# A change to a kernel

A Trainium2 kernel in raw Bass. Each change is traced through the code before it is run; then its result is given, and at the end why.

## The inputs

From the reference program:

~~~python
kernel_name = 'mk_macaron_d1_jaxref_r8_ab15b7'
~~~

The reference program's inputs, by name, type and shape:

~~~text
L0_attn_x: float32 [32, 256, 128]
L0_attn_Wqkv: float32 [384, 128]
L0_attn_bqkv: float32 [384]
L0_attn_Wout: float32 [128, 128]
L0_attn_bout: float32 [128]
L0_attn_proj: float32 [16, 8, 64]
L0_ffn_W1: float32 [128, 512]
L0_ffn_b1: float32 [512]
L0_ffn_W2: float32 [512, 128]
L0_ffn_b2: float32 [128]
L0_ffn_ln_gamma: float32 [128]
L0_ffn_ln_beta: float32 [128]
L0_ffn_Wr: float32 [128, 8]
L0_ffn_br: float32 [8]
~~~

## The kernel

This version passes the check below. Parts that the changes do not touch are left out, as marked.

~~~python
import math
from contextlib import ExitStack
import concourse.bass as bass
from concourse import mybir
F32 = mybir.dt.float32
F16 = mybir.dt.float16
F32R = mybir.dt.float32r
I32 = mybir.dt.int32
ALU = mybir.AluOpType
ACT = mybir.ActivationFunctionType
AX_X = mybir.AxisListType.X
P = 128
# ... lines 13 to 16 left out
class Steps:
    def __init__(self, eng, sem, before):
        self.eng, self.sem, self.before, self.n = eng, sem, before, 0
    def __call__(self, ins):
        self.n += 1
        ins.then_inc(self.sem, 1)
        self.eng.wait_ge(self.sem, self.before + self.n)
def changed(n):
    return max(1, int(n * SPARSITY / 2))
def macaron_kernel(nc, x_in, Wqkv, bqkv, Wout, bout, proj, W1, b1, W2, b2, gamma, beta, Wr, br, out):
    B, S, C = x_in.shape
    H, D, M = proj.shape
    FF = W1.shape[1]
    E = Wr.shape[1]
    G = B * S // P
    SUB = 4
    T = SUB * P
    NT = G // SUB
    NSEQ = T // S
    FC = FF // P
    K2 = 2 * FC
    PAIRS = H // 2
    HG = 4
    GROUPS = H // HG
    SETS = GROUPS // 2
    COPIES = P // (HG * D)
# ... lines 43 to 49 left out
    with ExitStack() as ctx:
        def sb(name, shape, dt=F32):
            return ctx.enter_context(nc.sbuf_tensor(name, shape, dt))
        def bank(name):
            return ctx.enter_context(nc.psum_tensor(name, [P, 512], F32))
        def sem(name):
            return ctx.enter_context(nc.semaphore(name))
# ... lines 57 to 60 left out
        w2 = [sb("w2_clean", [P, FC, P]), sb("w2_perturbed", [P, FC, P])]
        b1c = [sb("b1_clean", [P, FC]), sb("b1_perturbed", [P, FC])]
        b2c = [sb("b2_clean", [P, 1]), sb("b2_perturbed", [P, 1])]
# ... lines 64 to 80 left out
        w1h = [sb("w1h_clean", [P, FC, P], F32R), sb("w1h_perturbed", [P, FC, P], F32R)]
        w1l = [sb("w1l_clean", [P, FC, P], F32R), sb("w1l_perturbed", [P, FC, P], F32R)]
# ... lines 83 to 87 left out
        ab1 = sb("abs_b1", [P, FC])
        ab2 = sb("abs_b2", [P, 1])
        b_scaled = sb("b_scaled", [P, FC])
# ... lines 91 to 99 left out
        n_less = sb("n_less", [P, FC + 1])
        n_more = sb("n_more", [P, FC + 1])
# ... lines 102 to 105 left out
        eps_tile = sb("eps_tile", [P, SUB])
        spare = sb("spare", [P, 1])
        gelu_warm = sb("gelu_warm", [P, 1])
# ... lines 109 to 111 left out
        zeros = sb("zeros", [P, SUB])
# ... lines 113 to 116 left out
        xnTh = sb("xnTh", [P, T], F32R)
        xnTl = sb("xnTl", [P, T], F32R)
# ... lines 119 to 134 left out
        hid, yT = qf, kf[0:2]
        with ExitStack() as first_ffn:
            xnT_all = first_ffn.enter_context(nc.sbuf_tensor("xnT_all", [P, NT, T], F32))
            ytok_all = first_ffn.enter_context(nc.sbuf_tensor("ytok_all", [P, NT, SUB, C], F32))
            def fsb(name, shape, dt=F32):
                return first_ffn.enter_context(nc.sbuf_tensor(name, shape, dt))
            z_all = fsb("z_all", [P, G, E])
            zmax_all = fsb("zmax_all", [P, G])
            ez_all = fsb("ez_all", [P, G, E])
            rstd2_all = fsb("rstd2_all", [P, G])
# ... lines 145 to 148 left out
            with ExitStack() as search:
                def ssb(name, shape, dt=F32):
                    return search.enter_context(nc.sbuf_tensor(name, shape, dt))
                below = [ssb(f"below{g}", [P, 2, FF], F16) for g in range(2)]
                compared = ssb("compared", [P, 2, 2, FF], F16)
                ab1_row = ssb("abs_b1_row", [P, FF])
                ab2_row = ssb("abs_b2_row", [P, C])
                mag_w1 = ssb("abs_w1", [P, FF])
                scaled_w1 = ssb("scaled_w1", [P, FF])
                proj_copies = ssb("proj_copies", [P, H * M], F32R)
# ... lines 159 to 171 stand in the diff
        qk_stack = sb("qk_stack", [P, 2, GROUPS, T], F32R)
        aw = [sb(f"aw{i}", [P, NSEQ, 2, 2, AW]) for i in range(2)]
        ctxT = [sb(f"ctxT{i}", [P, T]) for i in range(2)]
        ctxv = sb("ctxv", [P, T])
        den = sb("den", [P, T])
# ... lines 177 to 181 left out
        bk = [bank(f"bank{i}") for i in range(8)]
        X_BANK = bk[7]
# ... lines 184 to 187 left out
        Y_BANK = [bk[3], bk[4]]
        YTOK_BANK = bk[5]
        L_BANK = bk[6]
        DIAG_BANK = [[bk[2], bk[3]], [bk[0], bk[1]]]
        CROSS_BANK = [bk[4], bk[5]]
# ... lines 193 to 199 stand in the diff
        w_loaded = sem("w_loaded")
        cols_loaded = sem("cols_loaded")
        late_loaded = sem("late_loaded")
# ... lines 203 to 241 left out
        proj_placed = sem("proj_placed")
        b_ready = sem("b_ready")
        z_normed = sem("z_normed")
        exp_ready = sem("exp_ready")
# ... lines 246 to 253 stand in the diff
        rstd2_ready = sem("rstd2_ready")
        logT_psum = sem("logT_psum")
        logT_ready = sem("logT_ready")
# ... lines 257 to 260 left out
        z_all_step = sem("z_all_step")
# ... lines 262 to 264 left out
        again_step = sem("again_step")
        xnT_split_again = sem("xnT_split_again")
        bias_step = sem("bias_step")
# ... lines 268 to 271 left out
        hid_psum = sem("hid_psum")
        hid_ready = sem("hid_ready")
        hid_used = sem("hid_used")
        y_ready = sem("y_ready")
        ytok_psum = sem("ytok_psum")
        y_added = sem("y_added")
        qk_psum = sem("qk_psum")
        qk_high_ready = sem("qk_high_ready")
        qk_low_ready = sem("qk_low_ready")
        stacked = [sem(f"stacked{g}") for g in range(GROUPS)]
        feat_psum = sem("feat_psum")
        feat_ready = sem("feat_ready")
        key_ready = sem("key_ready")
        shift_step = sem("shift_step")
        shift_ready = sem("shift_ready")
        v_psum = sem("v_psum")
        v_ready = sem("v_ready")
# ... lines 289 to 382 left out
        def _(act):
# ... lines 384 to 395 left out
            def ffn_body(t, n, first=False, last=False):
                for k in range(K2):
# ... lines 398 to 403 left out
                    nc.scalar.activation(hid[k % 4][:, :], H_BANK[k % 3][:, :], ACT.Gelu_apprx_tanh,
                                         bias=b1c[e][:, c:c + 1]).then_inc(hid_ready, 1)
# ... lines 406 to 408 left out
                    if k == 2 and not first:
                        act.wait_ge(hid_used, K2 * t)
                        nc.scalar.activation(yT[1][:, :], Y_BANK[1][:, :], ACT.Identity,
                                             bias=b2c[1][:, 0:1]).then_inc(y_ready, 1)
                    if k == 6:
                        act.wait_ge(hid_used, K2 * t + FC)
                        nc.scalar.activation(yT[0][:, :], Y_BANK[0][:, :], ACT.Identity,
                                             bias=b2c[0][:, 0:1]).then_inc(y_ready, 1)
# ... lines 417 to 421 left out
                if last:
                    act.wait_ge(hid_used, K2 * (t + 1))
                    nc.scalar.activation(yT[1][:, :], Y_BANK[1][:, :], ACT.Identity,
                                         bias=b2c[1][:, 0:1]).then_inc(y_ready, 1)
# ... lines 426 to 431 left out
            def gelu(e, q, k):
                act.wait_ge(hid_psum, q + k + 1)
                if e == 1 or not isinstance(q, int):
                    act.wait_ge(hid_used, q + k - 3)
                nc.scalar.activation(hid[k][:, :], (PH_BANK[k] if e else H_BANK[k % 2])[:, :], ACT.Gelu_apprx_tanh,
                                     bias=b1c[e][:, k:k + 1]).then_inc(hid_ready, 1)
            def clean_body(t, first, last):
                if first:
                    cnt_copy(0, 1)
                gelu(0, FC * t, 0)
                gelu(0, FC * t, 1)
                if first:
                    act.wait_ge(setup_psum, 1)
                    nc.scalar.copy(wv_t[:, :].rearrange("p (y o c) -> p y o c", y=2, o=SETS),
                                   TOK_BANK[:, 0:P].rearrange("p (o y c) -> p y o c", y=2, o=SETS)).then_inc(setup_copied, 1)
                    nc.scalar.copy(wout_t[:, :], TOK_BANK[:, P:2 * P]).then_inc(setup_copied, 1)
                    qk_cols = TOK_BANK[:, 2 * P:4 * P].rearrange("p (a o) -> p a o", a=2)
                    nc.scalar.copy(wqk_h[:, :, :], qk_cols).then_inc(setup_copied, 1)
                    nc.scalar.copy(wqk_t[:, :, :], qk_cols).then_inc(setup_copied, 1)
                act.wait_ge(logT_psum, t + 1)
                nc.scalar.copy(logT[:, :], L_BANK[:, 0:P]).then_inc(logT_ready, 1)
                if not last:
                    cnt_copy(2 * t + 1, 0)
                if not first:
                    ytok_keep(t - 1)
                gelu(0, FC * t, 2)
                act.wait_ge(z_psum, t + 1)
                nc.scalar.copy(z_all[:, bass.ds(t * SUB, SUB), :],
                               L_BANK[:, P:2 * P].rearrange("p (g w) -> p g w", g=SUB)[:, :, 0:E]).then_inc(z_raw_ready, 1)
                if not last:
                    cnt_copy(2 * t + 1, 1)
                gelu(0, FC * t, 3)
                if not last:
                    cnt_copy(2 * t + 2, 0)
                    act.wait_ge(xnT_kept, t + 1)
                    act.wait_ge(xnT_psum, t + 2)
                    nc.scalar.copy(xnTh[:, :], X_BANK[:, :]).then_inc(xnTh_step, 1)
                    xnT_copy(t + 1)
# ... lines 470 to 490 stand in the diff
                if to_last == 1:
# ... lines 492 to 506 stand in the diff
                    act.wait_ge(feat_psum, 4 * (GROUPS * i + g) + 2 * (a + 1))
                    if y == 0 and not (first and g < 2):
                        act.wait_ge(cross_psum, 2 * (GROUPS * i + g - 1))
                    if first and g == 0 and a == 1:
                        act.wait_ge(ytok_psum, 2 * NT)
                    nc.scalar.activation(dst[2 * (g % 2) + y][:, :], src[y][:, :], ACT.Relu).then_inc(feat_ready, 1)
            def normalise(n, tile):
                act.wait_ge(shift_ready, n - NT - 1)
                act.wait_ge(xnT_psum, n)
                for g in range(SUB):
                    last = nc.scalar.activation(xn[:, g, :], x[:, bass.ds(tile * SUB + g, 1), :], ACT.Identity,
                                                bias=shift[:, g:g + 1], scale=rstd[:, g:g + 1])
                last.then_inc(xn_ready, 1)
# ... lines 520 to 526 left out
            def qk_high(i, a, src=X_BANK):
                act.wait_ge(qk_psum, 2 * i + a + 1)
                if not (isinstance(i, int) and i == 0):
                    for g in range(GROUPS):
                        act.wait_ge(stacked[g], 16 * COPIES * i)
                nc.scalar.activation(qk_part[0][:, a, :], src[:, :], ACT.Identity,
                                     bias=bqk_sb[:, a:a + 1]).then_inc(qk_high_ready, 1)
            def ctx_copy(i, o, first=False):
# ... lines 535 to 539 left out
                nc.scalar.activation(ctxT[o][:, :], C_BANK[:, :], ACT.Identity,
                                     bias=delta_col[:, 0:1]).then_inc(ctxT_ready, 1)
# ... lines 542 to 567 left out
            nc.scalar.copy(xnTh[:, :], X_BANK[:, :]).then_inc(xnTh_step, 1)
            xnT_copy(0)
            act.wait_ge(b_loaded, 16 * N_B)
            clean_body(0, True, False)
            with act.Fori(1, NT - 1) as i:
                clean_body(i, False, False)
# ... lines 574 to 589 stand in the diff
            attn_body(1, 4, second=True)
            with act.Fori(2, NT - 2) as i:
# ... lines 592 to 599 left out
        def _(pool):
            nc.gpsimd.memset(minus_half[:, :], -0.5).then_inc(const_step, 1)
            nc.gpsimd.memset(eps_tile[:, :], EPS).then_inc(const_step, 1)
# ... lines 603 to 670 left out
            def split_w2(e):
                nc.gpsimd.tensor_copy(w2h[e][:, :, :], w2[e][:, :, :]).then_inc(w2_rounded, 1)
                pool.wait_ge(w2_rounded, e + 1)
                nc.gpsimd.tensor_tensor(w2l[e][:, :, :], w2[e][:, :, :], w2h[e][:, :, :].bitcast(F32),
                                        ALU.subtract).then_inc(w2_split, 1)
            def bout_add(i):
                xt = x[:, bass.ds(i * SUB, SUB), :]
                nc.gpsimd.tensor_tensor(xt, xt, bout_rows[:, :].unsqueeze(1).to_broadcast([P, SUB, C]),
                                        ALU.add).then_inc(bout_added, 1)
            def rows_low(n, high, low):
                pool.wait_ge(xnT_ready, n + 1)
                pool.wait_ge(xnTh_step, n + 1)
                nc.gpsimd.tensor_tensor(low[:, :], xnT[:, :], high[:, :].bitcast(F32),
# ... lines 684 to 690 stand in the diff
                pool.wait_ge(den_step, SUB * (i + 1))
                if not first:
                    pool.wait_ge(attn_psum, i)
                nc.gpsimd.tensor_tensor(ctxnT[:, :], ctxv[:, :], rden[:, :], ALU.mult).then_inc(ctxn_ready, 1)
            def attn_body(i, first=False, second=False, before_last=False, last=False):
# ... lines 696 to 706 left out
            nc.gpsimd.tensor_copy(w1h[0][:, :, :], w1[0][:, :, :]).then_inc(w1h_ready, 1)
            rstd_pow(0)
            pool.wait_ge(w1h_ready, 1)
            nc.gpsimd.tensor_tensor(w1l[0][:, :, :], w1[0][:, :, :], w1h[0][:, :, :].bitcast(F32),
                                    ALU.subtract).then_inc(clean_ready, 1)
# ... lines 712 to 719 left out
            def clean_body(t):
                rstd_pow(t + 1)
                second_norm(t + 1, t + 1, rstd2_all[:, bass.ds((t + 1) * SUB, SUB)])
                clean_low(t + 1)
                keep_xnT(t + 1)
# ... lines 725 to 751 left out
            clean_body(8)
            pool.wait_ge(proj_rounded, 1)
            nc.gpsimd.tensor_tensor(proj_copies[:, :], proj_copies[:, :].bitcast(F32), proj_parts[:, :].bitcast(F32),
                                    ALU.subtract).then_inc(feat_w_ready, 1)
            clean_body(9)
# ... lines 757 to 768 stand in the diff
                step(nc.gpsimd.tensor_tensor(t_, t_, s_, ALU.add))
                step(nc.gpsimd.tensor_scalar(s_, clean[:, :], SCALE, None, ALU.mult))
# ... lines 771 to 814 stand in the diff
            attn_body(2)
            pool.wait_ge(weights_ready, 2)
            for e in range(2):
                split_w2(e)
            with pool.Fori(3, NT - 2) as i:
# ... lines 820 to 827 left out
        def _(dve):
# ... lines 829 to 847 left out
            def stats_part(g, tile):
                V.bn_stats(bn6[:, g, :], x[:, bass.ds(tile * SUB + g, 1), :]).then_inc(stats_step, 1)
# ... lines 850 to 854 left out
                last.then_inc(stats_ready, 1)
            def stats(n, tile):
# ... lines 857 to 870 stand in the diff
                                           ALU.bitwise_or))
                compare(g)
# ... lines 873 to 890 left out
            def normalise(n, tile):
                dve.wait_ge(rstd_ready, n + 1)
                for g in range(SUB):
                    last = normalise_part(g, tile)
                last.then_inc(xn_ready, 1)
            def split(high, low, src, step, count, split_ready):
                V.tensor_copy(high[:, :], src).then_inc(step, 1)
                dve.wait_ge(step, count)
                V.tensor_tensor(low[:, :], src, high[:, :].bitcast(F32), ALU.subtract).then_inc(split_ready, 1)
# ... lines 900 to 902 left out
            def add_expert(t, e, tile):
# ... lines 904 to 908 left out
                last.then_inc(y_added, 1)
            def probabilities(t, powers):
                dve.wait_ge(ez_ready, t - NT + 1)
                step = Steps(dve, prob_step, 4 * (t - NT))
                step(V.tensor_reduce(esum[:, :], powers[:, :, 1:E], AX_X, ALU.add))
                step(V.tensor_tensor(etot[:, :], esum[:, :], powers[:, :, 0], ALU.add))
                step(V.reciprocal(erec[:, :], etot[:, :]))
                V.scalar_tensor_tensor(out=prob[:, 0, :], in0=powers[:, :, 0], scalar=0.5, in1=erec[:, :],
# ... lines 917 to 923 stand in the diff
                propose(2 * t + 1, 0)
                stats_part(1, t + 1)
                test(2 * t + 1, 0)
# ... lines 927 to 932 stand in the diff
                dve.wait_ge(xnT_psum, t + 1)
                decide(2 * t + 2, 0)
                dve.wait_ge(rstd_ready, t + 2)
                normalise_part(0, t + 1)
                propose(2 * t + 2, 0)
                normalise_part(1, t + 1)
                test(2 * t + 2, 0)
                decide(2 * t + 2, 1)
                normalise_part(2, t + 1)
                propose(2 * t + 2, 1)
                normalise_part(3, t + 1).then_inc(xn_ready, 1)
                test(2 * t + 2, 1)
            def logits_shifted():
# ... lines 946 to 948 left out
                V.tensor_tensor(z_all[:, :, :], z_all[:, :, :], zmax_all[:, :].unsqueeze(2).to_broadcast([P, G, E]),
                                ALU.subtract).then_inc(z_all_ready, 1)
            def all_probabilities():
                dve.wait_ge(exp_ready, 1)
                step = Steps(dve, prob_all_ready, 0)
                step(V.tensor_reduce(esum_all[:, :], ez_all[:, :, 1:E], AX_X, ALU.add))
                step(V.tensor_tensor(etot_all[:, :], esum_all[:, :], ez_all[:, :, 0], ALU.add))
                step(V.reciprocal(erec_all[:, :], etot_all[:, :]))
                V.scalar_tensor_tensor(out=prob_all[:, 0, :], in0=ez_all[:, :, 0], scalar=0.5, in1=erec_all[:, :],
# ... lines 958 to 966 stand in the diff
                dve.wait_ge(y_added, 2 * t + 2)
                for g in range(SUB):
                    xt = x[:, bass.ds(t * SUB + g, 1), :]
                    last = V.scalar_tensor_tensor(out=xt, in0=PTOK_BANK[:, g * P:(g + 1) * P],
                                                  scalar=prob_all[:, 1, bass.ds(t * SUB + g, 1)], in1=xt, op0=ALU.mult,
                                                  op1=ALU.add)
                last.then_inc(y_added, 1)
            def add_clean(t):
                for g in range(SUB):
                    xt = x[:, bass.ds(t * SUB + g, 1), :]
                    done = V.scalar_tensor_tensor(out=xt, in0=ytok_all[:, bass.ds(t, 1), g, :],
# ... lines 978 to 1023 stand in the diff
            def hid_low(u, k):
                dve.wait_ge(hid_ready, K2 * (u + NT) + k + 1)
# ... lines 1026 to 1029 left out
                V.tensor_tensor(hidl[k % 4], hid[k % 4][:, :], hidh[k % 4].bitcast(F32),
                                ALU.subtract).then_inc(low_dve, 1)
            def ffn_body(u, following, odd, first=False, last=False):
# ... lines 1033 to 1044 left out
                V.tensor_tensor(z[:, :, :], z[:, :, :], zmax[:, :].unsqueeze(2).to_broadcast([P, SUB, E]),
                                ALU.subtract).then_inc(z_ready, 1)
# ... lines 1047 to 1109 left out
            def values(i, par, src=JOB_BANK):
                dve.wait_ge(v_psum, i + 1)
                rows = v_aug[par][:, :, :].rearrange("p s (y w) -> p (s y) w", y=2)[:, :, 0:2 * HG * VW]
                rows = rows.rearrange("p r (h w) -> p r h w", w=VW)[:, :, :, 0:2 * D:2]
                V.tensor_tensor(rows, src[:, :].rearrange("p (r h d) -> p r h d", h=2 * HG, d=D),
                                bv_wide[:, :, :].rearrange("p s (y h d) -> p (s y) h d", y=2, d=D),
                                ALU.add).then_inc(v_ready, 1)
# ... lines 1117 to 1153 left out
            V.tensor_tensor(xnTl[:, :], xnT[:, :], xnTh[:, :].bitcast(F32), ALU.subtract).then_inc(xnT_split, 1)
# ... lines 1155 to 1162 left out
            V.scalar_tensor_tensor(out=logit_b[:, :], in0=br_rows[:, :], scalar=LOG2E, in1=L_BANK[:, 2 * P:2 * P + E],
                                   op0=ALU.mult, op1=ALU.add).then_inc(logit_b_copied, 1)
# ... lines 1165 to 1168 left out
            dve.wait_ge(rows_loaded, 16 * N_ROWS)
            for dst, src in ((ab1, b1c[0]), (ab2, b2c[0]), (ab1_row, ab1_row), (ab2_row, ab2_row)):
                magnitude(dst[:, :], src[:, :]).then_inc(bias_step, 1)
# ... lines 1172 to 1185 stand in the diff
            def perturb_matrix(g, w):
                step(V.tensor_scalar(tier[:, :], mag[g][:, :], found[g][:, 1:2].bitcast(F32), -2.0, ALU.is_ge, ALU.mult))
                step(V.scalar_tensor_tensor(out=tier[:, :], in0=mag[g][:, :], scalar=found[g][:, 0:1].bitcast(F32),
                                            in1=tier[:, :], op0=ALU.is_le, op1=ALU.add))
                step(V.scalar_tensor_tensor(out=tier[:, :], in0=tier[:, :], scalar=-1.0, in1=scaled[g][:, :],
                                            op0=ALU.max, op1=ALU.mult))
                step(V.tensor_tensor(w[1][:, :, :].rearrange(flat), w[0][:, :, :].rearrange(flat), tier[:, :], ALU.add))
            dve.wait_ge(scaled_ready, 2)
            perturb_matrix(0, w1)
# ... lines 1195 to 1215 stand in the diff
            attn_body(1, 1, 4, second=True)
            with dve.Fori(2, NT - 2, 2) as i:
                attn_body(i, 0, (i + 3) % NT)
# ... lines 1219 to 1228 left out
        def _(pe):
            mm = nc.tensor.matmul
# ... lines 1231 to 1242 left out
            def xn_transposed(n, dst=X_BANK):
                pe.wait_ge(xn_ready, n + 1)
                for g in range(SUB):
                    last = nc.tensor.transpose(dst[:, g * P:(g + 1) * P], xn[:, g, :], ident[:, :])
                last.then_inc(xnT_psum, 1)
            def mm3(dst, wh, wl, high=xnTh, low=xnTl):
                mm(dst, wh, high[:, :], start=True, stop=False)
                mm(dst, wh, low[:, :], start=False, stop=False)
                return mm(dst, wl, high[:, :], start=False, stop=True)
# ... lines 1252 to 1277 left out
            def clean_body(t, first, last):
                def hidden(k):
                    if k >= 2:
                        pe.wait_ge(hid_ready, FC * t + k - 1)
                    mm(H_BANK[k % 2][:, :], w1h[0][:, k, :], xnTh[:, :], start=True, stop=False)
                    mm(H_BANK[k % 2][:, :], w1l[0][:, k, :], xnTh[:, :], start=False, stop=False)
                    if k == 0:
                        pe.wait_ge(xnT_split, t + 1)
                    mm(H_BANK[k % 2][:, :], w1h[0][:, k, :], xnTl[:, :], start=False, stop=True).then_inc(hid_psum, 1)
                def output(k):
                    pe.wait_ge(hid_ready, FC * t + k + 1)
                    mm(Y_BANK[0][:, :], w2[0][:, k, :], hid[k][:, :], start=(k == 0), stop=(k == FC - 1)).then_inc(hid_used, 1)
# ... lines 1290 to 1317 left out
                output(2)
                if not last:
                    count(2 * t + 2, 1)
# ... lines 1321 to 1363 stand in the diff
                    qk_projected(0, 0)
# ... lines 1365 to 1392 stand in the diff
            def ffn_hidden(t, k, odd):
                e, c = divmod(k, FC)
                pe.wait_ge(hid_ready, K2 * t + (k - 2 if k >= 3 else (k - 1 if k < 2 else -2)))
                high, low = (anTh, anTl) if odd else (xnTh, xnTl)
                mm3(H_BANK[k % 3][:, :], w1h[e][:, c, :], w1l[e][:, c, :], high, low).then_inc(hid_psum, 1)
            def ffn_output(u, k):
                e, c = divmod(k, FC)
                pe.wait_ge(hid_ready, K2 * (u + NT) + k + 1)
# ... lines 1401 to 1411 left out
                last.then_inc(hid_used, 1)
# ... lines 1413 to 1459 left out
            def qk_projected(i, a, dst=X_BANK):
                mm3(dst[:, :], wqk_h[:, a, :], wqk_l[:, a, :], anTh, anTl).then_inc(qk_psum, 1)
# ... lines 1462 to 1548 left out
            def attn_body(i, par, first=False, second=False, last=False):
                for g in range(GROUPS):
# ... lines 1551 to 1563 left out
                    if g == 1 and not last:
                        pe.wait_ge(v_ready, i + 2)
# ... lines 1566 to 1575 left out
            clean_body(0, True, False)
            pe.wait_ge(setup_copied, 4)
            pe.wait_ge(logit_b_copied, 1)
            with pe.Fori(1, NT - 1) as i:
# ... lines 1580 to 1597 stand in the diff
            pe.wait_ge(proj_placed, 16 * COPIES // 2)
            features(0, 0)
            perturbed_transposed(NT - 1)
# ... lines 1601 to 1616 left out
def kernel(**inputs):
# ... lines 1618 to 1626 left out
    shape = arrays["in_L0_attn_x"].shape
# ... lines 1628 to 1631 left out
~~~

## The check

Each version is built for the chip and then run in the instruction-level simulator with its race detector on. The run must end, and the outputs must be finite and agree with the reference within bounds. A version can fail by a data race, a semaphore race, a deadlock, NaN or inf, wrong values, a read of memory that it has not written, or a refusal by the build. The simulator fills memory that was never written with NaN and refuses most reads of bytes that still belong to an earlier tile.

## Change 1, to the kernel above

~~~diff
--- before.py
+++ after.py
@@ -159,13 +159,10 @@
                 mag = [mag_w1, ssb("abs_w2", [P, FF])]
                 scaled = [scaled_w1, ssb("scaled_w2", [P, FF])]
                 tier = ssb("tier", [P, FF])
-            xpTh = fsb("xpTh", [P, T], F32R)
-            xpTl = fsb("xpTl", [P, T], F32R)
-            fh = [fsb(f"first_high{k}", [P, T], F32R) for k in range(FC)]
-            fl = [fsb(f"first_low{k}", [P, T], F32R) for k in range(FC)]
+            fh = [fsb(f"first_high{k}", [P, T], F32R) for k in range(2)]
+            fl = [fsb(f"first_low{k}", [P, T], F32R) for k in range(2)]
             pw2h = fsb("pw2h", [P, FC, P], F32R)
             pw2l = fsb("pw2l", [P, FC, P], F32R)
-            ROWS_OF = [(xpTh, xpTl), (xnTh, xnTl)]
         w2h = [sb("w2h_clean", [P, FC, P], F32R), sb("w2h_perturbed", [P, FC, P], F32R)]
         w2l = [sb("w2l_clean", [P, FC, P], F32R), sb("w2l_perturbed", [P, FC, P], F32R)]
         qk_part = [sb("qk_high", [P, 2, T], F32R), sb("qk_low", [P, 2, T], F32R)]
@@ -193,7 +190,7 @@
         Q_BANK, KEY_BANK = [bk[0], bk[4]], [bk[1], bk[5]]
         JOB_BANK = bk[2]
         PH_BANK = [bk[0], bk[1], bk[2], bk[4]]
-        PY_BANK, PTOK_BANK = [bk[5], bk[3]], bk[6]
+        PY_BANK, PTOK_BANK = bk[3], bk[6]
         C_BANK = bk[6]
         w1_loaded = sem("w1_loaded")
         w2_loaded = sem("w2_loaded")
@@ -246,8 +243,7 @@
         prob_all_ready = sem("prob_all_ready")
         first_w2h = sem("first_w2h")
         first_w2_split = sem("first_w2_split")
-        first_high_act = sem("first_high_act")
-        first_high_pool = sem("first_high_pool")
+        first_high = sem("first_high")
         first_low_dve = sem("first_low_dve")
         first_low_pool = sem("first_low_pool")
         ratio_step = sem("ratio_step")
@@ -470,21 +466,19 @@
                     cnt_copy(2 * t + 2, 1)
                 act.wait_ge(hid_used, FC * (t + 1))
                 nc.scalar.activation(yT[0][:, :], Y_BANK[0][:, :], ACT.Identity, bias=b2c[0][:, 0:1]).then_inc(y_ready, 1)
-            def first_high(t, k):
+            def hidden_high(t, k):
                 act.wait_ge(hid_ready, FC * (t + NT) + k + 1)
-                nc.scalar.copy(fh[k][:, :], hid[k][:, :]).then_inc(first_high_act, 1)
-            def perturbed_y(t, par):
-                act.wait_ge(hid_used, FC * (t + NT + 1))
-                nc.scalar.activation(yT[1][:, :], PY_BANK[par][:, :], ACT.Identity, bias=b2c[1][:, 0:1]).then_inc(y_ready, 1)
-            def perturbed_body(t, par, first=False, to_last=None):
+                nc.scalar.copy(fh[k][:, :], hid[k][:, :]).then_inc(first_high, 1)
+            def perturbed_body(t, first=False, to_last=None):
                 q = FC * (t + NT)
                 gelu(1, q, 0)
-                if to_last == 1:
-                    qk_high(0, 0)
+                hidden_high(t, 0)
                 gelu(1, q, 1)
-                first_high(t, 1)
+                hidden_high(t, 1)
                 if first:
                     ytok_keep(NT - 1, PTOK_BANK)
+                gelu(1, q, 2)
+                gelu(1, q, 3)
                 if to_last == 2:
                     act.wait_ge(xnT_kept, NT)
                     xnT_copy(NT)
@@ -492,15 +486,16 @@
                     qk_high(0, 1)
                 if to_last == 0:
                     xnT_copy(NT + 1)
-                gelu(1, q, 2)
-                if not first:
-                    perturbed_y(t - 1, 1 - par)
-                gelu(1, q, 3)
-                if to_last != 0:
-                    first_high(t, 3)
                 if first:
                     act.wait_ge(z_all_ready, 1)
                     nc.scalar.activation(ez_all[:, :, :], z_all[:, :, :], ACT.Exp, scale=1.0 / LOG2E).then_inc(exp_ready, 1)
+                    act.wait_ge(b_ready, 2)
+                act.wait_ge(hid_used, FC * (t + NT + 1))
+                nc.scalar.activation(yT[1][:, :], PY_BANK[:, :], ACT.Identity, bias=b2c[1][:, 0:1]).then_inc(y_ready, 1)
+                if first:
+                    nc.scalar.activation(gelu_warm[:, :], eps_tile[:, 0:1], ACT.Gelu_apprx_tanh)
+                if to_last == 2:
+                    qk_high(0, 0)
             def features(i, g, first):
                 for a, y in ((0, 0), (0, 1), (1, 1)):
                     src, dst = ((Q_BANK, qf), (KEY_BANK, kf))[a]
@@ -574,16 +569,14 @@
             clean_body(NT - 1, False, True)
             act.wait_ge(b_ready, 1)
             act.wait_ge(weights_ready, 1)
-            act.wait_ge(proj_placed, 16 * COPIES // 2)
+            act.wait_ge(bias_step, 4 + 2 * (FC + 1))
             act.wait_ge(late_loaded, 16 * N_LATE)
-            perturbed_body(0, 0, first=True)
-            with act.Fori(1, NT - 3, 2) as i:
-                perturbed_body(i, 1)
-                perturbed_body(i + 1, 0)
-            perturbed_body(NT - 3, 1, to_last=2)
-            perturbed_body(NT - 2, 0, to_last=1)
-            perturbed_body(NT - 1, 1, to_last=0)
-            perturbed_y(NT - 1, 1)
+            perturbed_body(0, first=True)
+            with act.Fori(1, NT - 3) as i:
+                perturbed_body(i)
+            perturbed_body(NT - 3, to_last=2)
+            perturbed_body(NT - 2, to_last=1)
+            perturbed_body(NT - 1, to_last=0)
             act.wait_ge(delta_ready, 1)
             features(0, 0, True)
             attn_body(0, 3, first=True)
@@ -684,7 +677,7 @@
                                         ALU.subtract).then_inc(xnT_split, 1)
             def rows_shift(n):
                 pool.wait_ge(rstd_ready, n + 1)
-                step = Steps(pool, shift_step, n - NT - 1)
+                step = Steps(pool, shift_step, n - NT - 2)
                 step(nc.gpsimd.tensor_tensor(mean_rstd[:, :], mv[:, :, 0], rstd[:, :], ALU.mult))
                 nc.gpsimd.tensor_tensor(shift[:, :], zeros[:, :], mean_rstd[:, :], ALU.subtract).then_inc(shift_ready, 1)
             def ctx_multiplied(i, first=False):
@@ -757,12 +750,11 @@
             pool.wait_ge(setup_copied, 4)
             nc.gpsimd.tensor_tensor(wqk_l[:, :, :], wqk_t[:, :, :], wqk_h[:, :, :].bitcast(F32),
                                     ALU.subtract).then_inc(feat_w_ready, 1)
-            with pool.Fori(10, NT - 3) as i:
+            with pool.Fori(10, NT - 1) as i:
                 clean_body(i)
             pool.wait_ge(bias_step, 4 + 2 * (FC + 1))
             step = Steps(pool, b_perturb_step, 0)
-            for cols, clean, pert, few in ((slice(0, FC), b1c[0], b1c[1], changed(FF) - 1),
-                                           (slice(FC, FC + 1), b2c[0], b2c[1], changed(C) - 1)):
+            def bias_perturbed(cols, clean, pert, few):
                 t_, s_ = b_tier[:, 0:clean.shape[1]], b_scaled[:, 0:clean.shape[1]]
                 step(nc.gpsimd.tensor_scalar(t_, n_more[:, cols], float(few), -2.0, ALU.is_le, ALU.mult))
                 step(nc.gpsimd.tensor_scalar(s_, n_less[:, cols], float(few), None, ALU.is_le))
@@ -771,44 +763,36 @@
                 step(nc.gpsimd.tensor_scalar(t_, t_, -1.0, None, ALU.max))
                 step(nc.gpsimd.tensor_tensor(t_, t_, s_, ALU.mult))
                 step(nc.gpsimd.tensor_tensor(pert[:, :], clean[:, :], t_, ALU.add))
-            nc.gpsimd.memset(b_scaled[:, :], 0.0).then_inc(b_ready, 1)
-            with pool.Fori(NT - 3, NT - 1) as i:
-                clean_body(i)
+            bias_perturbed(slice(0, FC), b1c[0], b1c[1], changed(FF) - 1)
+            nc.gpsimd.memset(zeros[:, :], 0.0).then_inc(b_ready, 1)
             pool.wait_ge(z_raw_ready, NT)
             pool.wait_ge(logit_b_copied, 1)
             pool.wait_ge(rstd2_ready, NT)
-            step = Steps(pool, z_all_step, 0)
-            step(nc.gpsimd.tensor_tensor(z_all[:, :, :], z_all[:, :, :],
-                                         rstd2_all[:, :].unsqueeze(2).to_broadcast([P, G, E]), ALU.mult))
+            z_step_ = Steps(pool, z_all_step, 0)
+            z_step_(nc.gpsimd.tensor_tensor(z_all[:, :, :], z_all[:, :, :],
+                                            rstd2_all[:, :].unsqueeze(2).to_broadcast([P, G, E]), ALU.mult))
             nc.gpsimd.tensor_tensor(z_all[:, :, :], z_all[:, :, :],
                                     logit_b[:, :].unsqueeze(1).to_broadcast([P, G, E]), ALU.add).then_inc(z_normed, 1)
+            bias_perturbed(slice(FC, FC + 1), b2c[0], b2c[1], changed(C) - 1)
+            nc.gpsimd.memset(zeros[:, :], 0.0).then_inc(b_ready, 1)
             pool.wait_ge(first_w2h, 1)
             nc.gpsimd.tensor_tensor(pw2l[:, :, :], w2[1][:, :, :], pw2h[:, :, :].bitcast(F32),
                                     ALU.subtract).then_inc(first_w2_split, 1)
-            def first_split(t, k):
-                pool.wait_ge(hid_ready, FC * (t + NT) + k + 1)
-                nc.gpsimd.tensor_copy(fh[k][:, :], hid[k][:, :]).then_inc(first_high_pool, 1)
-                if k == 0:
-                    pool.wait_ge(first_high_pool, 2 * t + 1)
-                else:
-                    pool.wait_ge(first_high_pool, 2 * t + 2)
-                nc.gpsimd.tensor_tensor(fl[k][:, :], hid[k][:, :], fh[k][:, :].bitcast(F32),
+            def hidden_low(t):
+                pool.wait_ge(hid_ready, FC * (t + NT) + 1)
+                pool.wait_ge(first_high, 2 * t + 1)
+                nc.gpsimd.tensor_tensor(fl[0][:, :], hid[0][:, :], fh[0][:, :].bitcast(F32),
                                         ALU.subtract).then_inc(first_low_pool, 1)
-            def perturbed_body(t):
-                first_split(t, 0)
-                first_split(t, 2)
-            pool.wait_ge(proj_placed, 16 * COPIES // 2)
-            for t in range(4):
-                perturbed_body(t)
+            with pool.Fori(0, 4) as i:
+                hidden_low(i)
             rstd_pow(NT)
-            for t in range(4, NT - 2):
-                perturbed_body(t)
+            with pool.Fori(4, NT - 2) as i:
+                hidden_low(i)
             rstd_pow(NT + 1)
-            perturbed_body(NT - 2)
-            first_split(NT - 1, 0)
+            hidden_low(NT - 2)
+            hidden_low(NT - 1)
             rstd_pow(NT + 2)
-            nc.gpsimd.memset(zeros[:, :], 0.0).then_inc(shift_step, 1)
-            pool.wait_ge(shift_step, 1)
+            pool.wait_ge(b_ready, 2)
             rows_shift(NT + 2)
             attn_body(0, first=True)
             attn_body(1, second=True)
@@ -857,14 +841,13 @@
                 for g in range(SUB):
                     stats_part(g, tile)
                 stats_end(n)
-            def rank_biases(chunks):
-                for c in chunks:
-                    if c >= 2:
-                        dve.wait_ge(bias_step, 4 + 2 * (c - 1))
-                    one, every = (ab1[:, c:c + 1], ab1_row) if c < FC else (ab2[:, 0:1], ab2_row)
-                    for way, (n_, op) in enumerate(((n_less, ALU.is_lt), (n_more, ALU.is_gt))):
-                        V.tensor_scalar(compared[:, way, c % 2, 0:every.shape[1]], every[:, :], one, None, op, ALU.add,
-                                        accum_out=n_[:, c:c + 1]).then_inc(bias_step, 1)
+            def rank_bias(c, way):
+                if c >= 2:
+                    dve.wait_ge(bias_step, 4 + 2 * (c - 1))
+                one, every = (ab1[:, c:c + 1], ab1_row) if c < FC else (ab2[:, 0:1], ab2_row)
+                n_, op = ((n_less, ALU.is_lt), (n_more, ALU.is_gt))[way]
+                V.tensor_scalar(compared[:, way, c % 2, 0:every.shape[1]], every[:, :], one, None, op, ALU.add,
+                                accum_out=n_[:, c:c + 1]).then_inc(bias_step, 1)
             first_step = Steps(dve, search_step, 0)
             def first_trial(g):
                 first_step(V.tensor_tensor(trial[g][:, :], found[g][:, :], bits[:, 0:1].to_broadcast([P, 2]),
@@ -917,7 +900,7 @@
                                        op0=ALU.mult, op1=ALU.mult)
                 step(V.scalar_tensor_tensor(out=prob[:, 1, :], in0=esum[:, :], scalar=0.5, in1=erec[:, :],
                                             op0=ALU.mult, op1=ALU.mult))
-            def clean_body(t):
+            def clean_body(t, rank=None):
                 decide(2 * t + 1, 0)
                 dve.wait_ge(rstd2_ready, t + 1)
                 stats_part(0, t + 1)
@@ -927,6 +910,8 @@
                 stats_part(2, t + 1)
                 stats_part(3, t + 1)
                 stats_end(t + 1)
+                if rank is not None:
+                    rank_bias(rank // 2, rank % 2)
                 decide(2 * t + 1, 1)
                 propose(2 * t + 1, 1)
                 test(2 * t + 1, 1)
@@ -958,9 +943,8 @@
                                        op0=ALU.mult, op1=ALU.mult)
                 step(V.scalar_tensor_tensor(out=prob_all[:, 1, :], in0=esum_all[:, :], scalar=0.5, in1=erec_all[:, :],
                                             op0=ALU.mult, op1=ALU.mult))
-            def split_again(t, par):
-                high, low = ROWS_OF[par]
-                split(high, low, xnT_all[:, bass.ds(t, 1), :].rearrange("p a t -> p (a t)"), again_step, t + 1,
+            def split_again(t):
+                split(xnTh, xnTl, xnT_all[:, bass.ds(t, 1), :].rearrange("p a t -> p (a t)"), again_step, t + 1,
                       xnT_split_again)
             def add_perturbed(t):
                 dve.wait_ge(ytok_psum, NT + t + 1)
@@ -978,46 +962,40 @@
                                                   scalar=prob_all[:, 0, bass.ds(t * SUB + g, 1)], in1=xt, op0=ALU.mult,
                                                   op1=ALU.add)
                 done.then_inc(y_added, 1)
-            def first_low(t, k):
-                dve.wait_ge(hid_ready, FC * (t + NT) + k + 1)
-                if k == 1:
-                    dve.wait_ge(first_high_act, 2 * t + 1)
-                else:
-                    dve.wait_ge(first_high_act, 2 * t + 2)
-                V.tensor_tensor(fl[k][:, :], hid[k][:, :], fh[k][:, :].bitcast(F32), ALU.subtract).then_inc(first_low_dve, 1)
-            def perturbed_body(t, par, first=False, third=False, to_last=None):
+            def hidden_low(t):
+                dve.wait_ge(hid_ready, FC * (t + NT) + 2)
+                dve.wait_ge(first_high, 2 * t + 2)
+                V.tensor_tensor(fl[1][:, :], hid[1][:, :], fh[1][:, :].bitcast(F32), ALU.subtract).then_inc(first_low_dve, 1)
+            def perturbed_body(t, first=False, third=False, to_last=None):
                 if to_last == 2:
                     normalise(NT, 0)
-                if to_last != 0:
-                    dve.wait_ge(hid_psum, FC * (t + NT))
-                    split_again(t + 1, 1 - par)
                 if to_last == 1:
                     qk_low(0, 0)
+                    normalise(NT + 1, 1)
+                if to_last == 0:
+                    values(0, 0, X_BANK)
+                hidden_low(t)
+                if not first:
+                    add_perturbed(t - 1)
+                if third:
+                    stats(NT, 0)
                 if to_last == 2:
                     stats(NT + 1, 1)
-                if not first:
-                    add_clean(t)
-                first_low(t, 1)
+                dve.wait_ge(hid_psum, FC * (t + NT + 1))
+                if to_last != 0:
+                    split_again(t + 1)
                 if to_last == 2:
                     split_xnT(NT, anTh, anTl)
                 if to_last == 1:
                     qk_low(0, 1)
-                    normalise(NT + 1, 1)
-                    stats(NT + 2, 2)
                 if to_last == 0:
                     split_xnT(NT + 1, anTh, anTl)
-                else:
-                    first_low(t, 3)
                 if first:
                     all_probabilities()
                     dve.wait_ge(ytok_kept, NT)
-                    add_clean(t)
-                else:
-                    add_perturbed(t - 1)
-                if third:
-                    stats(NT, 0)
+                add_clean(t)
                 if to_last == 1:
-                    values(0, 0, X_BANK)
+                    stats(NT + 2, 2)
             def hid_high(u, k):
                 dve.wait_ge(hid_ready, K2 * (u + NT) + k + 1)
                 V.tensor_copy(hidh[k % 4], hid[k % 4][:, :]).then_inc(high_dve, 1)
@@ -1172,14 +1150,13 @@
             clean_body(2)
             dve.wait_ge(x_loaded, 16 * (N_X - 1))
             dve.wait_ge(bias_step, 4)
-            for c in range(FC + 1):
-                rank_biases(range(c, c + 1))
-                clean_body(3 + c)
+            for r in range(2 * (FC + 1)):
+                clean_body(3 + r, rank=r)
             dve.wait_ge(late_ready, 1)
             V.tensor_tensor(delta_rows[:, :], delta_rows[:, :], ident[:, :], ALU.mult).then_inc(delta_step, 1)
             dve.wait_ge(delta_step, 1)
             V.tensor_reduce(delta_col[:, :], delta_rows[:, :], AX_X, ALU.add).then_inc(delta_ready, 1)
-            with dve.Fori(4 + FC, NT - 1) as i:
+            with dve.Fori(5 + 2 * FC, NT - 1) as i:
                 clean_body(i)
             search_end()
             step = Steps(dve, perturb_step, 0)
@@ -1195,21 +1172,21 @@
             V.tensor_copy(w1h[1][:, :, :], w1[1][:, :, :]).then_inc(w1h_p_ready, 1)
             dve.wait_ge(w1h_p_ready, 1)
             V.tensor_tensor(w1l[1][:, :, :], w1[1][:, :, :], w1h[1][:, :, :].bitcast(F32), ALU.subtract).then_inc(weights_ready, 1)
-            split_again(0, 0)
+            dve.wait_ge(hid_psum, FC * NT)
+            split_again(0)
             perturb_matrix(1, w2)
             V.tensor_copy(pw2h[:, :, :], w2[1][:, :, :]).then_inc(first_w2h, 1)
             V.memset(spare[:, :], 0.0).then_inc(weights_ready, 1)
             logits_shifted()
             dve.wait_ge(bv_ready, SUB)
-            perturbed_body(0, 0, first=True)
-            perturbed_body(1, 1)
-            perturbed_body(2, 0, third=True)
-            with dve.Fori(3, NT - 3, 2) as i:
-                perturbed_body(i, 1)
-                perturbed_body(i + 1, 0)
-            perturbed_body(NT - 3, 1, to_last=2)
-            perturbed_body(NT - 2, 0, to_last=1)
-            perturbed_body(NT - 1, 1, to_last=0)
+            perturbed_body(0, first=True)
+            perturbed_body(1)
+            perturbed_body(2, third=True)
+            with dve.Fori(3, NT - 3) as i:
+                perturbed_body(i)
+            perturbed_body(NT - 3, to_last=2)
+            perturbed_body(NT - 2, to_last=1)
+            perturbed_body(NT - 1, to_last=0)
             add_perturbed(NT - 1)
             key_features(0, 0, True)
             attn_body(0, 0, 3, first=True)
@@ -1321,43 +1298,56 @@
                 output(3)
                 if not last:
                     total(2 * t + 2, 1)
-            def perturbed_body(t, par, first=False, second=False, to_last=None):
-                high, low = ROWS_OF[par]
+            def perturbed_body(t, first=False, second=False, to_last=None):
                 def hidden(k):
                     if first and k < 2:
                         pe.wait_ge(hid_ready, FC * NT)
                     else:
                         pe.wait_ge(hid_ready, FC * (t + NT) + k - 3)
-                    mm3(PH_BANK[k][:, :], w1h[1][:, k, :], w1l[1][:, k, :], high, low).then_inc(hid_psum, 1)
+                    mm3(PH_BANK[k][:, :], w1h[1][:, k, :], w1l[1][:, k, :]).then_inc(hid_psum, 1)
+                def output(k):
+                    start, stop = k == 0, k == FC - 1
+                    if k < 2:
+                        pe.wait_ge(first_high, 2 * t + k + 1)
+                        if k == 0:
+                            pe.wait_ge(first_low_pool, t + 1)
+                        else:
+                            pe.wait_ge(first_low_dve, t + 1)
+                        mm(PY_BANK[:, :], pw2h[:, k, :], fh[k][:, :], start=start, stop=False)
+                        mm(PY_BANK[:, :], pw2h[:, k, :], fl[k][:, :], start=False, stop=False)
+                        last = mm(PY_BANK[:, :], pw2l[:, k, :], fh[k][:, :], start=False, stop=stop)
+                    else:
+                        pe.wait_ge(hid_ready, FC * (t + NT) + k + 1)
+                        last = mm(PY_BANK[:, :], w2[1][:, k, :], hid[k][:, :], start=start, stop=stop)
+                    last.then_inc(hid_used, 1)
                 pe.wait_ge(xnT_split_again, t + 1)
                 hidden(0)
+                hidden(1)
                 if first:
-                    hidden(1)
                     pe.wait_ge(z_raw_ready, NT)
                     pe.wait_ge(logit_b_copied, 1)
                     clean_transposed(NT - 1, PTOK_BANK)
                     pe.wait_ge(ytok_kept, NT - 1)
-                    hidden(2)
-                    hidden(3)
+                else:
+                    perturbed_transposed(t - 1, second)
+                hidden(2)
+                hidden(3)
+                if first:
                     pe.wait_ge(first_w2_split, 1)
                 else:
-                    perturbed_output(t - 1, 1 - par, 1)
-                    if to_last == 2:
-                        xn_transposed(NT)
-                    hidden(1)
-                    if to_last == 1:
-                        pe.wait_ge(qk_low_ready, 1)
-                        qk_projected(0, 1)
-                    perturbed_output(t - 1, 1 - par, 2)
-                    hidden(2)
-                    if to_last == 0:
-                        pe.wait_ge(v_ready, 1)
-                        xn_transposed(NT + 1)
-                    perturbed_output(t - 1, 1 - par, 3)
-                    hidden(3)
-                perturbed_output(t, par, 0)
-                if not first:
-                    perturbed_transposed(t - 1, second)
+                    pe.wait_ge(y_ready, NT + t)
+                output(0)
+                output(1)
+                if to_last == 2:
+                    xn_transposed(NT)
+                if to_last == 1:
+                    pe.wait_ge(qk_low_ready, 1)
+                    qk_projected(0, 1)
+                if to_last == 0:
+                    pe.wait_ge(v_ready, 1)
+                    xn_transposed(NT + 1)
+                output(2)
+                output(3)
                 if to_last == 2:
                     pe.wait_ge(feat_w_ready, 2)
                     pe.wait_ge(xnT_split, NT + 1)
@@ -1365,28 +1355,12 @@
                 if to_last == 1:
                     pe.wait_ge(qk_low_ready, 2)
                     v_projected(0, X_BANK)
-            def perturbed_output(t, par, k, whole=False):
-                dst, start, stop = PY_BANK[par], k == 0, k == FC - 1
-                if whole:
-                    pe.wait_ge(hid_ready, FC * (t + NT) + k + 1)
-                    last = mm(dst[:, :], w2[1][:, k, :], hid[k][:, :], start=start, stop=stop)
-                else:
-                    if k % 2 == 1:
-                        pe.wait_ge(first_high_act, 2 * t + k // 2 + 1)
-                        pe.wait_ge(first_low_dve, 2 * t + k // 2 + 1)
-                    else:
-                        pe.wait_ge(first_high_pool, 2 * t + k // 2 + 1)
-                        pe.wait_ge(first_low_pool, 2 * t + k // 2 + 1)
-                    mm(dst[:, :], pw2h[:, k, :], fh[k][:, :], start=start, stop=False)
-                    mm(dst[:, :], pw2h[:, k, :], fl[k][:, :], start=False, stop=False)
-                    last = mm(dst[:, :], pw2l[:, k, :], fh[k][:, :], start=False, stop=stop)
-                last.then_inc(hid_used, 1)
             def perturbed_transposed(t, first=False):
                 pe.wait_ge(y_ready, NT + t + 1)
                 if first:
                     pe.wait_ge(ytok_kept, NT)
                 else:
-                    pe.wait_ge(y_added, 2 * t + 2)
+                    pe.wait_ge(y_added, 2 * t + 1)
                 for g in range(SUB):
                     last = nc.tensor.transpose(PTOK_BANK[:, g * P:(g + 1) * P], yT[1][:, g * P:(g + 1) * P], ident[:, :])
                 last.then_inc(ytok_psum, 1)
@@ -1580,18 +1554,13 @@
                 clean_body(i, False, False)
             clean_body(NT - 1, False, True)
             pe.wait_ge(weights_ready, 1)
-            perturbed_body(0, 0, first=True)
-            perturbed_body(1, 1, second=True)
-            with pe.Fori(2, NT - 4, 2) as i:
-                perturbed_body(i, 0)
-                perturbed_body(i + 1, 1)
-            perturbed_body(NT - 4, 0)
-            perturbed_body(NT - 3, 1, to_last=2)
-            perturbed_body(NT - 2, 0, to_last=1)
-            perturbed_body(NT - 1, 1, to_last=0)
-            perturbed_output(NT - 1, 1, 1)
-            perturbed_output(NT - 1, 1, 2, whole=True)
-            perturbed_output(NT - 1, 1, 3, whole=True)
+            perturbed_body(0, first=True)
+            perturbed_body(1, second=True)
+            with pe.Fori(2, NT - 3) as i:
+                perturbed_body(i)
+            perturbed_body(NT - 3, to_last=2)
+            perturbed_body(NT - 2, to_last=1)
+            perturbed_body(NT - 1, to_last=0)
             pe.wait_ge(wout_placed, 16 * H)
             pe.wait_ge(qk_low_ready, 2)
             pe.wait_ge(v_ready, 1)
~~~

### Trace

**Step 1. Hunks in order.**
- SBUF: xpTh, xpTl and ROWS_OF go. fh and fl shrink from FC tiles to two each.
- PY_BANK becomes bk[3] alone. first_high_act and first_high_pool merge into first_high.
- ACT: high parts only for k = 0, 1. The PY read moves to the body's end. qk_high(0,0) moves to the end of body NT-3. A gelu warm-up is added, and a bias_step wait replaces proj_placed.
- Pool: shift_step base changes, all clean bodies run before the biases, b_ready gets two increments (memsets of zeros), and only fl[0] is made.
- DVE: rank_bias is split into ten calls. split_again uses xnTh/xnTl. The add, stats, normalise and values calls are reordered.
- PE: output(k) is local, y_added wait is 2t+1, loops have step 1.

**Step 2. Do the new fh, fl, pw2h, pw2l addresses still meet proj_copies?** FC = 4, so FF = 512. The search region holds below 2×2048 bytes, compared 4096, ab1_row 2048, ab2_row 512 (C = 128), mag_w1 2048, scaled_w1 2048, then proj_copies at 14848. The new tiles are fh 0..4096, fl 4096..8192, pw2h ..10240, pw2l ..12288. None reaches proj_copies, so the dropped proj_placed wait is not needed for them. mag_w1 under pw2l is last read in perturb_matrix(0), before first_w2h, for which Pool waits. ACT writes fh after `act.wait_ge(weights_ready, 1)`, which follows search_end.

**Step 3. hid, fh, fl reuse.** ACT in body t: gelu(1,q,k) waits hid_used q+k-3, which is output(k) of body t-1. output(0) waited first_high 2t+1 and first_low_pool t+1; output(1) waited 2t+2 and first_low_dve t+1. So all readers of hid[0], hid[1], fh and fl from t-1 are finished. first_high counts: body 0 gives 1, 2; body 1 gives 3, 4; body 15 would give 31, 32. Pool waits 2t+1 and DVE 2t+2, which match.

**Step 4. PY_BANK = bk[3], one bank.** output(0) of body t starts a group after `pe.wait_ge(y_ready, NT + t)`, which is ACT's read of body t-1. In body 0, clean_transposed(NT-1) uses the last clean yT[0], whose ACT copy read the same bank. Its internal wait is left out. yT[1] is rewritten after hid_used FC*(t+NT+1), behind PE's transposes of t-1 in PE order.

**Step 5. y_added, a suspected hang.** add_perturbed(t) holds the unchanged `dve.wait_ge(y_added, 2 * t + 2)`. The new DVE order is add_clean(0); add_perturbed(0), add_clean(1). Counting only printed increments gives 1 before add_perturbed(0), yet 2 is required. The passing version, counted the same way, has 2NT-1 before add_perturbed(NT-1) and waits 2NT. So the passing code must have at least one earlier increment in left-out lines. With base 1, its PE wait 2t+2 equals add_perturbed(t-1) exactly. In the new order add_clean(t) brings 2t+2, the wait of add_perturbed(t), and add_perturbed(t-1) brings 2t+1, the new PE wait. The constants agree.

**Step 6. xnTh as the only buffer.** split_again(0) waits hid_psum FC*NT, and body t waits FC*(t+NT+1) before split_again(t+1), so all four hidden products of t have read. PE then waits xnT_split_again t+2. For t = 0: hid_psum 4*NT+4, split count 2, PE body 1 waits 2. Any clean logits product on xnTh stands in left-out lines.

**Step 7. PH banks and features.** hidden(k) waits FC*(t+NT)+k-3, the previous gelu k. After body NT-1, output(3) waits for the last gelu, so features(0,0) may use bk[0], bk[4], bk[1], bk[5]. ACT's write to qf follows hid_used of the whole body.

**Step 8. Bias and Pool.** bias_perturbed closes over step; z_step_ avoids rebinding it. The final step of each call waits before its memset. ACT waits b_ready 1 for b1c[1] and 2 for b2c[1]. zeros is read in rows_shift after b_ready 2. shift_step: n = NT+2 has base 0 and waits 1; n = NT+3 has base 1. The removed memset increment matches. rank_bias counts are 5+2c+way; the wait 4+2(c-1) covers slot c-2. Clean bodies 3..12, then Fori(13, NT-1).

**Step 9. The hand-over bodies.** NT-3: DVE normalise(NT), PE xn_transposed(NT) after output(1), ACT xnT_copy after gelu 3, DVE split_xnT, PE qk_projected(0,0), ACT qk_high(0,0) last. No cycle. NT-2: qk_low(0,0), then normalise(NT+1) overwrites xn after the qk product that followed the transposes. PE waits qk_low_ready 1, then ACT qk_high(0,1), DVE qk_low(0,1), PE v_projected. NT-1: values waits v_psum, PE waits v_ready 1, xn_transposed, ACT, split_xnT. No cycle. rstd_pow(NT+1) follows stats(NT+1), which follows normalise(NT); NT+2 is similar.

**Step 10. Memory over xnT_all.** w2h, w2l and qk_part take 16384 bytes from its start, and qk_stack follows. values has 8 rows × 8 × D = 512, so D = 8; if C = H*D this gives H = 16 and GROUPS = 4, and qk_stack covers bytes 16384..32768, tiles 8..15. If NT = 16, tile 15 is read by split_again(NT-1). Formerly that read preceded qk_low(0,0), and so qk_projected(0,1) and qk_high(0,1). Now it follows qk_low(0,0). A stacking DMA released by qk_high_ready 2 alone would be unordered with it; one released by qk_low_ready 2 is ordered, since qk_low(0,1) comes after split_again. The stacking waits are left out. values also precedes add_clean(NT-1), as it did before the change, harmful only if v_aug lies over ytok_all, which is not printed.

**Step 11. Legality.** Mixing split F32R products and a plain F32 product in one group has start only at k = 0 and stop at k = 3. The gelu warm-up reads eps_tile, set early. SBUF use shrinks.

**Step 12. Weighing.** Every printed count agrees. The riskiest new access is the late read of xnT_all tile NT-1 against the stacking of qk_stack. It is closed if the unseen DMA waits for qk_low(0,1), which follows `split_again(t + 1)`; otherwise a data race would come first. The forecast is a pass, with that reservation.

Verdict before the run: it passes the check (chance of passing: 64 in 100).

### Result

The version passed the check. It also gave the right result on a Trainium2 chip.

## Why change 1 passed

A near version failed with a data race:

~~~text
PsumBankConflict: PSUM bank conflict (core 0): Activation READ(bank5) and the earlier PE WRITE(bank5) both use PSUM bank 5, partitions 0-31, and nothing orders them: the earlier instruction is PE instruction #1491 and engine Activation is only synchronized with PE instructions through #1487.
Prior Instruction I-4782 :  PE Matmult out=[dt.float32@bank5_set:[[512, 128], [1, 512]]] in=[dt.float32r@qk_stack_set+264192:[[4096, 64], [1, 512]], dt.float32r@proj_parts_set+65664:[[1024, 64], [1, 128]]] start_tensor_calc=True stop_tensor_calc=True tile_size=(64, 128) tile_position=(64, 0)  update:S[feat_psum]++1
[cut]
~~~

From that version to this one:

~~~diff
--- before.py
+++ after.py
@@ -191,5 +191,5 @@
         JOB_BANK = bk[2]
         PH_BANK = [bk[0], bk[1], bk[2], bk[4]]
-        PY_BANK, PTOK_BANK = bk[5], bk[6]
+        PY_BANK, PTOK_BANK = bk[3], bk[6]
         C_BANK = bk[6]
         w1_loaded = sem("w1_loaded")
~~~

The easiest place to break is the hand-over from the last perturbed body to the features. ACT now reads `PY_BANK` at the end of `perturbed_body(NT - 1)`, after `hid_used`. PE goes on to `features(0, 0)` and reaches the `y_ready` wait only in the `perturbed_transposed(NT - 1)` that follows. No printed line makes the feature products wait for that read, so they must write other banks. They write `Q_BANK, KEY_BANK = [bk[0], bk[4]], [bk[1], bk[5]]`; `PY_BANK, PTOK_BANK = bk[3], bk[6]` keeps the output sum out of that set.

The near version had `bk[5]`. Its message names PE #1491, a product from `qk_stack` into bank 5 that updates `feat_psum`, and an Activation read of bank 5 ordered only through #1487. The message does not print that read. The two versions differ only in the bank of `PY_BANK`, and the printed PE write is a feature product, so the read must be that of `PY_BANK[:, :]` into `yT[1]`. The PSUM page's rule is that two engines on one bank and quadrant must be ordered. The kernel before the change also used `bk[3]` for its last body, as `PY_BANK[1]`.

A single bank is safe between bodies: PE runs `pe.wait_ge(y_ready, NT + t)` before `output(0)` overwrites it. The `y_added` order also holds: `2 * t + 1` follows from `add_perturbed` now preceding `add_clean`.

The trace in hindsight. The forecast was right, but the trace missed the near version's hazard. Step 4 noted bk[3] and closed its reuse between bodies with `y_ready`. Step 7 is false in its reasoning: "output(3) waits for the last gelu, so features(0,0) may use bk[0], bk[4], bk[1], bk[5]". The last gelu frees `PH_BANK`, banks 0, 1, 2 and 4. It says nothing of ACT's PY read, which is issued after it, and the step never asks where that still pending read lies; that read is on bank 3, disjoint from the features.

Step 5 inferred one earlier `y_added` increment from left-out lines; its recount holds. Step 10 guessed NT = 16 and 8 rows for D; the message's row step 4096 confirms GROUPS = 4. The pass shows that the stacking and `v_aug` doubts did no harm in the check.

To carry over. When an accumulator's PSUM read moves to the end of a loop body, list the banks that PE writes after the last body before it waits for that read, and check that the accumulator's bank is not among them.
